# A change to a kernel

A Trainium2 kernel in raw Bass. Each change is traced through the code before it is run; then its result is given, and at the end why.

## The inputs

From the reference program:

~~~python
kernel_name = 'mk_conv_seq_d4_conv_nchw512_r4_0f64cb'
~~~

The reference program's inputs, by name, type and shape:

~~~text
x: float32 [8, 128, 32, 32]
L0_conv_gn_w: float32 [128]
L0_conv_gn_b: float32 [128]
L0_conv_qkv_w: float32 [384, 128]
L0_conv_qkv_b: float32 [384]
L0_conv_proj_w: float32 [128, 128]
L0_conv_proj_b: float32 [128]
L1_conv_gamma: float32 [128]
L1_conv_beta: float32 [128]
L1_conv_w_qkv: float32 [384, 128]
L1_conv_b_qkv: float32 [384]
L1_conv_w_proj: float32 [128, 128]
L1_conv_b_proj: float32 [128]
L2_conv_gn_gamma: float32 [128]
L2_conv_gn_beta: float32 [128]
L2_conv_wq: float32 [128, 128]
L2_conv_bq: float32 [128]
L2_conv_wk: float32 [128, 128]
L2_conv_bk: float32 [128]
L2_conv_wv: float32 [128, 128]
L2_conv_bv: float32 [128]
L2_conv_wp: float32 [128, 128]
L2_conv_bp: float32 [128]
L3_conv_gamma: float32 [128]
L3_conv_beta: float32 [128]
L3_conv_wq: float32 [128, 128]
L3_conv_bq: float32 [128]
L3_conv_wk: float32 [128, 128]
L3_conv_bk: float32 [128]
L3_conv_wv: float32 [128, 128]
L3_conv_bv: float32 [128]
L3_conv_wo: float32 [128, 128]
L3_conv_bo: float32 [128]
~~~

## The kernel

This version passes the check below. Parts that the changes do not touch are left out, as marked.

~~~python
from contextlib import ExitStack
import concourse.bass as bass
from concourse import mybir
ALU = mybir.AluOpType
ACT = mybir.ActivationFunctionType
AX = mybir.AxisListType
F32 = mybir.dt.float32
BF16 = mybir.dt.bfloat16
F32R = mybir.dt.float32r
P = 128
T = 1024
B = 8
HALF = 512
TILES = T // P
GROUP = 4
HEADS = 8
CH = P // HEADS
QUAD = 4
TERMS = 6
KS = TERMS * CH
KM = KS + 3
W_Q, W_K, W_V, W_GAMMA, W_BETA, W_BQ, W_BK = 0, P, 2 * P, 3 * P, 3 * P + 1, 3 * P + 2, 3 * P + 3
NG = 3 * P + 4
W_P, W_BP, W_BV = NG, NG + P, NG + P + 1
NO = P + 1
NW = NG + NO + 1
def set_up_constants(nc, pool, gmat, ident, ready):
    nc.gpsimd.memset(gmat[:, :], 1.0 / GROUP).then_inc(ready, 1)
    pool.wait_ge(ready, 1)
    blocks = gmat[:, :].rearrange("p (g r) -> p g r", r=GROUP)
    nc.gpsimd.affine_select(out=blocks, in_=blocks, compare_op=ALU.is_ge, fill=0.0, base=0,
                            pattern=[[-GROUP, P // GROUP], [0, GROUP]], channel_multiplier=1).then_inc(ready, 1)
    pool.wait_ge(ready, 2)
    nc.gpsimd.affine_select(out=blocks, in_=blocks, compare_op=ALU.is_ge, fill=0.0, base=GROUP - 1,
                            pattern=[[GROUP, P // GROUP], [0, GROUP]], channel_multiplier=-1).then_inc(ready, 1)
    nc.gpsimd.memset(ident[:, :], 0.0).then_inc(ready, 1)
    pool.wait_ge(ready, 4)
    nc.gpsimd.affine_select(out=ident[:, :], in_=ident[:, :], compare_op=ALU.not_equal, fill=1.0, base=0,
                            pattern=[[-1, P]], channel_multiplier=1).then_inc(ready, 1)
def combine_weights(nc, to, wg):
    nc.tensor.matmul(to[:, P:2 * P], wg[:, W_V:W_V + P], wg[:, W_P:W_P + P], start=True, stop=True)
    nc.tensor.matmul(to[:, 2 * P:3 * P], wg[:, W_BV:W_BV + 1].to_broadcast([P, P]), wg[:, W_P:W_P + P], start=True, stop=True)
class Own:
    def __init__(self, eng, sem):
        self.eng, self.sem, self.n = eng, sem, 0
    def mark(self, instruction):
        instruction.then_inc(self.sem, 1)
        self.n += 1
    def wait(self):
        self.eng.wait_ge(self.sem, self.n)
    def done(self, instruction):
        self.mark(instruction)
        self.wait()
    def drain(self):
        self.eng.sem_inc(self.sem, -self.n)
        self.n = 0
def many_heads(nc, ctx0, kept, x, w, bv, out):
    EPS = 1e-5
    NEXT_EPS = 1e-6
    GROUPS = 2 * TILES
    UNITS = QUAD * TILES
    MH = UNITS // 2
    LEAD = 12
    AVG, K0, K1, MAX1, Q0, Q1, V0, V1, MAX0, O0, O1 = 0, 3, 4, 5, 6, 7, 8, 11, 13, 14, 15
    STATS = 8
    PAIRS = 2 * B // 2
    BANKS = 3
    STEP = 2 * UNITS
    CONSTS = 6
    def bank(n):
        return n % STEP % BANKS if n % STEP < STEP - 1 else 1
    def last_in_bank(n):
        return next(m for m in range(n - 1, n - 5, -1) if bank(m) == bank(n))
    ctx = ExitStack()
    with ctx:
        def sb(name, shape, dt=F32):
            return ctx.enter_context(nc.sbuf_tensor("h_" + name, shape, dt))
        def psum(name, shape):
            return ctx.enter_context(nc.psum_tensor("h_" + name, shape, F32))
        def sem(name):
            return ctx0.enter_context(nc.semaphore("h_" + name))
        qrep = [sb(f"qrep{i}", [P, 2, HEADS, HALF], BF16) for i in range(2)]
        krep = [sb(f"krep{i}", [P, HEADS, T], BF16) for i in range(2)]
        vT = [sb(f"vT{i}", [P, TILES, HEADS, 32]) for i in range(2)]
        probs = [sb(f"probs{i}", [P, QUAD, HALF]) for i in range(2)]
        x_in = sb("x_in", [P, T])
        wg = sb("wg", [P, NW])
        bvb = sb("bvb", [P, P])
        h = sb("h", [P, T])
        parts = {"q": sb("qp", [P, 3, T], BF16), "k": sb("kp", [P, 3, T], BF16)}
        rest = sb("rest", [P, T])
        full, av, num, den, rden, rrep, attn, x_res, wo, gmat, ident, exponent, den_dram, rden_dram = (
            kept[name] for name in ("full", "av", "num", "den", "rden", "rrep", "attn", "x_res", "wo", "gmat", "ident",
                                    "exponent", "den_dram", "rden_dram"))
        y = sb("y", [P, T])
        half_nmax = sb("half_nmax", [P, 2, UNITS])
        nmax = sb("nmax", [P, UNITS])
        nrest = sb("nrest", [P, MH])
        nparts = [sb(f"nparts{i}", [P, 3, MH], BF16) for i in range(2)]
        mrow = [sb(f"mrow{i}", [3 * MH, P], BF16) for i in range(2)]
        bst = sb("bst", [P, 2, 6])
        mv = sb("mv", [P, 2])
        st2 = sb("st2", [P, 2])
        gs = sb("gs", [P, 2])
        co = sb("co", [P, 6])
        s_ps = [psum(f"s_ps{i}", [P, HALF]) for i in range(BANKS)]
        st_ps = [psum(f"st_ps{i}", [P, HALF]) for i in range(BANKS)]
        pv_ps = psum("pv", [P, HALF])
        misc = psum("misc", [P, HALF])
        misc_bf = misc[:, :].bitcast(BF16)
        consts = sem("consts")
        ones = sem("ones")
        kq_full = sem("kq_full")
        max_done = sem("max_done")
        scores_ready = sem("scores_ready")
        st_ready = sem("st_ready")
        exp_done = sem("exp_done")
        pv_done = sem("pv_done")
        pv_free = sem("pv_free")
        misc_act = sem("misc_act")
        misc_dve = sem("misc_dve")
        misc_for_act = sem("misc_for_act")
        misc_for_dve = sem("misc_for_dve")
        stats_ready = sem("stats_ready")
        coef_ready = sem("coef_ready")
        scale_ready = sem("scale_ready")
        h_ready = sem("h_ready")
        evacuated = sem("evacuated")
        parts_ready = sem("parts_ready")
        parts_free = sem("parts_free")
        rep_ready = sem("rep_ready")
        nmax_ready = sem("nmax_ready")
        nparts_ready = sem("nparts_ready")
        mrow_dma = sem("mrow_dma")
        av_ready = sem("av_ready")
        av_free = sem("av_free")
        o_in = sem("o_in")
        den_ready = sem("den_ready")
        rden_ready = sem("rden_ready")
        attn_ready = sem("attn_ready")
        y_ready = sem("y_ready")
        g_in = sem("g_in")
        rep_dma, load_dma, av_dma, den_dma, store_dma = (
            sem(n) for n in ("rep_dma", "load_dma", "av_dma", "den_dma", "store_dma"))
        act_own, dve_own, pool_own = sem("act_own"), sem("dve_own"), sem("pool_own")
        block = ctx.enter_context(nc.Block())
        def split_parts(engine, own, which):
            tt, whole, (lead, middle, last) = engine.tensor_tensor, full[which][:, :], (parts[which][:, p, :] for p in range(3))
            own.mark(tt(middle, whole, lead, ALU.subtract))
            own.done(tt(rest[:, :], whole, lead, ALU.subtract))
            own.done(tt(last, rest[:, :], middle, ALU.subtract))
        @block.sync
        def _(sp):
            def load_g(row, layer, columns=NG):
                sp.dma_start(x_in[:, :], row).then_inc(load_dma, 16)
                sp.dma_start(wg[:, 0:columns], w[layer, :, 0:columns]).then_inc(load_dma, 16)
                sp.dma_start(bvb[:, :], bv[layer, :, :].to_broadcast([P, P])).then_inc(load_dma, 16)
            def replicate(par, u, rows=None):
                sp.wait_ge(parts_ready, 2 * u + 1)
                for term, part in enumerate((0, 1, 2, 0, 1, 0)):
                    sp.dma_start(krep[par][term * CH:(term + 1) * CH, :, :], parts["k"][:, part, :]).then_inc(rep_dma, 16)
                sp.wait_ge(parts_ready, 2 * u + 2)
                if rows is not None:
                    sp.wait_ge(mrow_dma, 16 * rows)
                for term, part in enumerate((0, 0, 0, 1, 1, 2)):
                    for th in range(2):
                        sp.dma_start(qrep[par][term * CH:(term + 1) * CH, th, :, :],
                                     parts["q"][:, part, th * HALF:(th + 1) * HALF]).then_inc(rep_dma, 16)
                sp.wait_ge(rep_dma, 16 * 3 * TERMS)
                sp.sem_inc(rep_dma, -16 * 3 * TERMS)
                sp.sem_inc(rep_ready, 1)
                sp.sem_inc(parts_free, 1)
            load_g(x[0, :, :], 0)
            sp.wait_ge(load_dma, 48)
            sp.sem_inc(load_dma, -48)
            sp.sem_inc(g_in, 1)
            replicate(0, 0)
            sp.sem_inc(parts_ready, -2)
            sp.wait_ge(y_ready, 1)
            sp.sem_inc(y_ready, -1)
            load_g(x[1, :, :], 0)
            sp.wait_ge(load_dma, 48)
            sp.sem_inc(load_dma, -48)
            sp.sem_inc(g_in, 1)
            def last_output(row):
                kept["gather"](sp, 1, av_dma)
                sp.dma_start(x_res[:, :], row).then_inc(load_dma, 16)
                sp.wait_ge(av_dma, 16 * 2 * (QUAD + 1))
                sp.sem_inc(av_dma, -16 * 2 * (QUAD + 1))
                sp.sem_inc(av_free, 1)
                sp.dma_start(den[:, :], den_dram.rearrange("h (p t) -> (h p) t", p=CH)).then_inc(den_dma, 16)
                sp.wait_ge(den_dma, 16)
                sp.sem_inc(den_dma, -16)
                sp.sem_inc(den_ready, 1)
            def spread():
                sp.dma_start(rden_dram.rearrange("h (p t) -> (h p) t", p=CH), rden[:, :]).then_inc(den_dma, 16)
                sp.wait_ge(den_dma, 16)
                sp.dma_start(rrep[:, :], rden_dram.rearrange("h (a t) -> h a t", a=1).to_broadcast([HEADS, CH, T])).then_inc(den_dma, 16)
                sp.wait_ge(load_dma, 16)
                sp.sem_inc(load_dma, -16)
                sp.wait_ge(den_dma, 32)
                sp.sem_inc(den_dma, -32)
                sp.sem_inc(o_in, 1)
            def image(n):
                return x[n, :, :] if n < B else out[n % B, :, :]
            def body(pair, first=False, last=False):
                for u in range(2):
                    i = 2 * pair + u
                    if first and u == 0:
                        sp.sem_inc(av_ready, 1)
                        sp.sem_inc(rden_ready, 1)
                    else:
                        sp.wait_ge(av_ready, 2 * u + 1)
                        last_output(image(i - 1))
                        sp.wait_ge(rden_ready, u + 1)
# ... lines 216 to 219 left out
                    if not (first and u == 0):
                        sp.dma_start(out[(i + B - 1) % B, :, :], y[:, :]).then_inc(store_dma, 16)
                        sp.wait_ge(store_dma, 16)
                        sp.sem_inc(store_dma, -16)
                    loads = 4
                    if last and u == 1:
                        loads = 1
                    else:
                        load_g(image(i + 2), (i + 2) // B, NW if last else NG)
                    sp.dma_start(wo[:, :], w[i // B, :, W_P:W_P + NO]).then_inc(load_dma, 16)
                    sp.wait_ge(load_dma, 16 * loads)
                    sp.sem_inc(load_dma, -16 * loads)
                    sp.sem_inc(g_in, 1)
                    sp.wait_ge(av_ready, 2 * u + 2)
                    kept["gather"](sp, 0, av_dma)
                if not last:
                    sp.sem_inc(parts_ready, -4)
# ... lines 237 to 239 left out
            for pair in range(PAIRS):
                body(pair, pair == 0, pair == PAIRS - 1)
            sp.wait_ge(av_dma, 16 * (QUAD + 1))
        @block.gpsimd
        def _(pool):
            own = Own(pool, pool_own)
            set_up_constants(nc, pool, gmat, ident, consts)
            nc.gpsimd.memset(exponent[:, :], -0.5).then_inc(consts, 1)
            pool.wait_ge(consts, CONSTS)
            def coefficients(u):
                pool.wait_ge(coef_ready, u + 1)
                tt = nc.gpsimd.tensor_tensor
                own.done(tt(co[:, 4:5], co[:, 1:2], exponent[:, :], ALU.pow))
                own.done(tt(co[:, 2:3], co[:, 4:5], wg[:, W_GAMMA:W_GAMMA + 1], ALU.mult))
                own.done(tt(co[:, 5:6], gs[:, 0:1], co[:, 2:3], ALU.mult))
                own.done(tt(co[:, 3:4], wg[:, W_BETA:W_BETA + 1], co[:, 5:6], ALU.subtract))
                pool.sem_inc(scale_ready, 1)
            def split(n, which):
                pool.wait_ge(evacuated, n)
                split_parts(nc.gpsimd, own, which)
                pool.sem_inc(parts_ready, 1)
            def normalise(n):
                pool.wait_ge(o_in, n)
                nc.gpsimd.tensor_tensor(attn[:, :], num[:, :], rrep[:, :], ALU.mult).then_inc(attn_ready, 1)
            def split_max(n, th):
                pool.wait_ge(nmax_ready, n)
                new, to = nmax[:, th * MH:(th + 1) * MH], nparts[th]
                own.done(nc.gpsimd.tensor_scalar(to[:, 0, :], new, 1.0, None, ALU.mult))
                own.done(nc.gpsimd.tensor_tensor(nrest[:, :], new, to[:, 0, :], ALU.subtract))
                own.done(nc.gpsimd.tensor_scalar(to[:, 1, :], nrest[:, :], 1.0, None, ALU.mult))
                own.done(nc.gpsimd.tensor_tensor(to[:, 2, :], nrest[:, :], to[:, 1, :], ALU.subtract))
                pool.sem_inc(nparts_ready, 1)
            coefficients(0)
            for par in range(2):
                own.done(nc.gpsimd.memset(krep[par][KS:KM, :, :], 1.0))
                own.done(nc.gpsimd.memset(vT[par][:, :, :, CH:32], 1.0))
            pool.sem_inc(ones, 1)
            pool.sem_inc(coef_ready, -1)
# ... lines 278 to 304 left out
        def _(dve):
            own = Own(dve, dve_own)
            def statistics(part):
                if part < 2:
                    own.mark(nc.vector.bn_stats(bst[:, part, :], x_in[:, part * HALF:(part + 1) * HALF]))
                elif part == 2:
                    own.wait()
                    own.mark(nc.vector.bn_aggr(mv[:, :], bst[:, :, :]))
                else:
                    own.wait()
                    own.mark(nc.vector.tensor_copy(st2[:, 0:1], mv[:, 0:1]))
                    nc.vector.scalar_tensor_tensor(out=st2[:, 1:2], in0=mv[:, 0:1], scalar=mv[:, 0:1], in1=mv[:, 1:2],
                                                   op0=ALU.mult, op1=ALU.add).then_inc(stats_ready, 1)
            def coefficients(n, eps=EPS, of_next=False):
                dve.wait_ge(misc_for_dve, n)
                own.done(nc.vector.tensor_copy(gs[:, :], misc[:, 0:2]))
                if of_next:
                    own.done(nc.vector.tensor_copy(kept["value_weights"][:, :], misc[:, P:3 * P]))
                dve.sem_inc(misc_dve, 1)
                own.done(nc.vector.scalar_tensor_tensor(out=co[:, 0:1], in0=gs[:, 0:1], scalar=gs[:, 0:1],
                                                        in1=gs[:, 1:2], op0=ALU.mult, op1=ALU.subtract))
                nc.vector.tensor_scalar(co[:, 1:2], co[:, 0:1], -1.0, eps, ALU.mult, ALU.add).then_inc(coef_ready, 1)
            def values(n, par, c, of_next=False):
                dve.wait_ge(misc_for_dve, n)
                if of_next:
                    nc.vector.tensor_tensor(
                        full["v"][:, c * HALF:(c + 1) * HALF].rearrange("p (s c) -> p s c", s=4),
                        misc[:, :].rearrange("p (s c) -> p s c", s=4),
                        kept["value_weights"][:, P:2 * P].rearrange("p (a c) -> p a c", a=1).to_broadcast([P, 4, P]),
                        ALU.add).then_inc(misc_dve, 1)
                    return
                nc.vector.tensor_tensor(
                    vT[par][:, 4 * c:4 * c + 4, :, 0:CH],
                    misc[:, :].rearrange("p (s h c) -> p s h c", s=4, h=HEADS),
                    bvb[:, :].rearrange("p (a h c) -> p a h c", a=1, h=HEADS).to_broadcast([P, 4, HEADS, CH]),
                    ALU.add).then_inc(misc_dve, 1)
            def invert(n):
                dve.wait_ge(den_ready, n)
                nc.vector.reciprocal(rden[:, :], den[:, :]).then_inc(rden_ready, 1)
            def output(n, c, nothing=False):
                dve.wait_ge(misc_for_dve, n)
                if not nothing:
                    own.done(nc.vector.scalar_tensor_tensor(
                        out=y[:, c * HALF:(c + 1) * HALF], in0=misc[:, :], scalar=wo[:, P:P + 1],
                        in1=x_res[:, c * HALF:(c + 1) * HALF], op0=ALU.add, op1=ALU.add))
                dve.sem_inc(misc_dve, 1)
                dve.sem_inc(y_ready, 1)
            def maximum(n, unit, offset=0):
                for c in range(2):
                    dve.wait_ge(scores_ready, 2 * (n + offset) + c + 1)
                    reduce = nc.vector.tensor_reduce(half_nmax[:, c, unit:unit + 1], s_ps[bank(2 * n + c)][:, :],
                                                     AX.X, ALU.max, negate=True)
                    if unit % MH != MH - 1 or c == 0:
                        reduce.then_inc(max_done, 1)
                    else:
                        own.done(reduce)
                        dve.sem_inc(max_done, 1)
                        half = slice(unit + 1 - MH, unit + 1)
                        nc.vector.tensor_tensor(nmax[:, half], half_nmax[:, 0, half], half_nmax[:, 1, half],
                                                ALU.min).then_inc(nmax_ready, 1)
            dve.wait_ge(g_in, 1)
            for part in range(4):
                statistics(part)
            coefficients(1)
            for n, which in enumerate(("k", "q")):
# ... lines 370 to 372 left out
            values(2, 0, 0)
            dve.wait_ge(misc_for_dve, 3)
            own.done(nc.vector.tensor_tensor(
                vT[0][:, 4:8, :, 0:CH], misc[:, :].rearrange("p (s h c) -> p s h c", s=4, h=HEADS),
                bvb[:, :].rearrange("p (a h c) -> p a h c", a=1, h=HEADS).to_broadcast([P, 4, HEADS, CH]), ALU.add))
            dve.sem_inc(misc_dve, 1)
            dve.sem_inc(y_ready, 1)
            dve.sem_inc(misc_for_dve, -3)
            for unit in range(2 * LEAD):
                maximum(unit - 2 * LEAD, unit, 2 * LEAD)
            dve.sem_inc(scores_ready, -4 * LEAD)
            dve.wait_ge(g_in, 2)
            for part in range(4):
                statistics(part)
            own.wait()
            dve.sem_inc(g_in, -2)
            own.drain()
            def body(first=False, last=False):
                for s in range(4):
                    u = s // 2
                    no_output = first and u == 0
                    for k in range(GROUPS):
                        if s % 2 == 0:
                            base = 5 * u
                            if k == AVG + 1:
                                coefficients(base + 1, *((NEXT_EPS, True) if last and u == 1 else ()))
                            if k == 5:
                                if no_output:
                                    dve.sem_inc(den_ready, 1)
                                else:
                                    invert(u + 1)
                            if k == V0 + 1:
                                values(base + 2, 1 - u, 0, last and u == 1)
                            if k == V1 + 1:
                                values(base + 3, 1 - u, 1, last and u == 1)
                            if k == O0 + 1:
                                output(base + 4, 0, no_output)
                        for unit in (2 * k, 2 * k + 1):
                            if s % 2 == 1 and unit % 2 == 1 and STATS <= k < STATS + 4 and not (last and s == 3):
                                if k == STATS:
                                    dve.wait_ge(g_in, u + 1)
                                statistics(k - STATS)
                            if not (last and s == 3 and unit + 2 * LEAD >= UNITS):
                                maximum(UNITS * s + unit, (unit + 2 * LEAD) % UNITS)
                    if s % 2 == 0:
                        output(5 * u + 5, 1, no_output)
                if last:
                    dve.sem_inc(scores_ready, 4 * LEAD)
                if not last:
                    dve.sem_inc(g_in, -2)
                dve.sem_inc(misc_for_dve, -10)
                dve.sem_inc(den_ready, -2)
                dve.sem_inc(scores_ready, -4 * STEP)
                own.drain()
            for pair in range(PAIRS):
                body(pair == 0, pair == PAIRS - 1)
        @block.scalar
        def _(act):
            own = Own(act, act_own)
            def evacuate(n, which, c, hold=False):
                act.wait_ge(misc_for_act, n)
                bias = wg[:, W_BQ:W_BQ + 1] if which == "q" else wg[:, W_BK:W_BK + 1]
                cols = slice(c * HALF, (c + 1) * HALF)
                own.mark(nc.scalar.activation(full[which][:, cols], misc[:, :], ACT.Identity, bias=bias))
            def leading(which, c):
                cols = slice(c * HALF, (c + 1) * HALF)
                own.mark(nc.scalar.copy(parts[which][:, 0, cols], full[which][:, cols]))
            def normalise(c):
                cols = slice(c * HALF, (c + 1) * HALF)
                nc.scalar.activation(h[:, cols], x_in[:, cols], ACT.Identity, bias=co[:, 3:4],
                                     scale=co[:, 2:3]).then_inc(h_ready, 1)
            def max_rows(n, th):
                act.wait_ge(misc_for_act, n)
                own.mark(nc.scalar.copy(mrow[th][:, :], misc_bf[0:3 * MH, 0:P]))
            def send_max_rows(step, th):
                own.wait()
                act.sem_inc(misc_act, 1)
                par, quad = step // 2 % 2, step % 2
                act.dma_start(qrep[par][KS:KM, th, quad * QUAD:(quad + 1) * QUAD, :],
                              mrow[th][:, :]).then_inc(mrow_dma, 16)
            def sums(n, quad, th):
                act.wait_ge(pv_done, n + 2)
                own.mark(nc.scalar.copy(av[quad][:, th * HALF:(th + 1) * HALF], pv_ps[:, :]))
            act.wait_ge(scale_ready, 1)
            act.sem_inc(scale_ready, -1)
            normalise(0)
            normalise(1)
            for n, (which, c) in enumerate((("k", 0), ("k", 1), ("q", 0), ("q", 1))):
                evacuate(n + 1, which, c)
                own.wait()
                act.sem_inc(misc_act, 1)
                leading(which, c)
                own.wait()
                if c == 1:
                    act.sem_inc(kq_full, 1)
            max_rows(5, 0)
            send_max_rows(0, 0)
            act.sem_inc(misc_for_act, -5)
            own.drain()
            def body(first=False, last=False):
                for s in range(4):
                    u, quad = s // 2, s % 2
                    base = 8 * u + 6 * quad
                    order = [MAX1, MAX0] if quad else [K0, K1, MAX1, Q0, Q1, MAX0]
                    if last and s == 3:
                        order = [MAX1]
                    for k in range(GROUPS):
                        g = GROUPS * s + k
                        act.wait_ge(pv_done, g + 1)
                        sums_due = k % TILES == 1 and not (first and g == 1)
                        if sums_due:
                            if k > TILES and quad == 0:
                                if first and u == 0:
                                    act.sem_inc(av_free, 1)
                                act.wait_ge(av_free, u + 1)
                            sums(g - 1, quad if k > TILES else 1 - quad, 0 if k > TILES else 1)
                        for j in range(QUAD):
                            n = QUAD * g + j
                            act.wait_ge(st_ready, n + 1)
                            nc.scalar.activation(probs[g % 2][:, j, :], st_ps[bank(n)][:, :], ACT.Exp,
                                                 scale=1.0 / CH ** 0.5).then_inc(exp_done, 1)
                            if j == 0 and sums_due:
                                own.wait()
# ... lines 496 to 504 left out
                                    own.wait()
                                    act.sem_inc(misc_act, 1)
                            if quad == 0 and not (last and u == 1):
                                if j == 1 and k - 1 in (K0, K1, Q0, Q1):
                                    leading("k" if k - 1 in (K0, K1) else "q", int(k - 1 in (K1, Q1)))
                                if j == 3 and k - 1 in (K1, Q1):
                                    own.wait()
                                    act.sem_inc(evacuated, 1)
                            if j % 2 == 1 and k == K0 - 1 and quad == 0:
                                if j == 1:
                                    act.wait_ge(scale_ready, u + 1)
                                normalise(j // 2)
                        if k in order:
                            n = base + order.index(k) + 1
                            if k in (MAX0, MAX1):
                                max_rows(n, 1 if k == MAX1 else 0)
                            else:
                                if k == K0:
                                    act.wait_ge(parts_free, u + 1)
                                evacuate(n, "k" if k in (K0, K1) else "q", int(k in (K1, Q1)))
                if not last:
                    act.sem_inc(misc_for_act, -16)
                act.sem_inc(pv_done, -4 * GROUPS)
                act.sem_inc(st_ready, -4 * GROUPS * QUAD)
                act.sem_inc(av_free, -2)
                act.sem_inc(scale_ready, -2)
                act.sem_inc(parts_free, -2)
                own.drain()
            for pair in range(PAIRS):
                body(pair == 0, pair == PAIRS - 1)
            act.wait_ge(pv_done, 2)
            own.done(nc.scalar.copy(av[1][:, HALF:T], pv_ps[:, :]))
        @block.tensor
        def _(pe):
            def project(c, column, ready):
                in_columns(misc, wg[:, column:column + P], h[:, c * HALF:(c + 1) * HALF]).then_inc(ready, 1)
            def project_values(c, of_next=False):
                weights = kept["value_weights"][:, 0:P] if of_next else wg[:, W_V:W_V + P]
                for n in range(4):
                    t = 4 * c + n
                    product = in_columns(misc[:, n * P:(n + 1) * P], h[:, t * P:(t + 1) * P], weights)
                product.then_inc(misc_for_dve, 1)
            def project_output(c):
                in_columns(misc, wo[:, 0:P], attn[:, c * HALF:(c + 1) * HALF]).then_inc(misc_for_dve, 1)
            def average():
                nc.tensor.matmul(misc[:, 0:2], gmat[:, :], st2[:, :], start=True, stop=True).then_inc(misc_for_dve, 1)
            def transpose_max(th):
                nc.tensor.transpose(misc_bf[0:3 * MH, 0:P], nparts[th][:, :, :].rearrange("p a b -> p (a b)"),
                                    ident[:, :]).then_inc(misc_for_act, 1)
            def group_products(step, k):
                par, quad = step // 2, step % 2
                for j in range(QUAD):
                    product = nc.tensor.matmul(pv_ps[32 * j:32 * j + 32, :], vT[par][:, k % TILES, quad * QUAD + j, :],
                                               probs[k % 2][:, j, :], start=(k % TILES == 0),
                                               stop=(k % TILES == TILES - 1))
                return product
            def in_columns(to, stationary, moving):
                for j in range(P // 32):
                    columns = slice(32 * j, 32 * j + 32)
                    product = nc.tensor.matmul(to[columns, :], stationary[:, columns], moving, start=True, stop=True)
                return product
            def row_scores(n, par, quad, unit, c):
                th, head, tile = unit // MH, quad * QUAD + unit % MH // (TILES // 2), unit % (TILES // 2)
                in_columns(s_ps[bank(n)], qrep[par][0:KS, th, head, tile * P:(tile + 1) * P],
                           krep[par][0:KS, head, c * HALF:(c + 1) * HALF]).then_inc(scores_ready, 1)
            pe.sem_inc(pv_done, 2)
            pe.sem_inc(exp_done, QUAD)
            pe.sem_inc(pv_free, 1)
            pe.wait_ge(consts, 3)
            pe.wait_ge(stats_ready, 1)
            average()
            pe.wait_ge(misc_dve, 1)
            pe.wait_ge(h_ready, 2)
            project(0, W_K, misc_for_act)
            pe.wait_ge(misc_act, 1)
            project(1, W_K, misc_for_act)
            pe.wait_ge(misc_act, 2)
            project(0, W_Q, misc_for_act)
            pe.wait_ge(misc_act, 3)
            project(1, W_Q, misc_for_act)
            pe.wait_ge(misc_act, 4)
            project_values(0)
            pe.wait_ge(misc_dve, 2)
            project_values(1)
            pe.wait_ge(misc_dve, 3)
            pe.wait_ge(rep_ready, 1)
            for unit in range(2 * LEAD):
                for c in range(2):
                    n = 2 * unit + c - 4 * LEAD
                    if last_in_bank(n) >= -4 * LEAD:
                        pe.wait_ge(max_done, last_in_bank(n) + 1 + 4 * LEAD)
                    row_scores(n, 0, 0, unit, c)
                if unit == MH + 3:
                    pe.wait_ge(nparts_ready, 1)
                    transpose_max(0)
# ... lines 600 to 609 left out
            def body(first=False, last=False):
                for s in range(4):
# ... lines 612 to 614 left out
                    def products(k):
                        g = GROUPS * s + k
                        pe.wait_ge(exp_done, QUAD * (g + 2))
                        if k % TILES == 0:
                            pe.wait_ge(pv_free, 2 * s + k // TILES + 1)
                        group_products((s if k >= 0 else s - 1) % 4, k % GROUPS).then_inc(pv_done, 1)
                    def in_shared_bank(k):
# ... lines 622 to 639 left out
                        elif k == AVG:
                            pe.wait_ge(misc_act, a + 1)
                            pe.wait_ge(stats_ready, u + 1)
                            if last and u == 1:
                                combine_weights(nc, misc, wg)
                            average()
                        elif k == K0:
                            pe.wait_ge(misc_dve, d + 1)
                            pe.wait_ge(h_ready, 2 * (u + 1))
                            project(0, W_K, misc_for_act)
                        elif k == K1:
                            pe.wait_ge(misc_act, a + 2)
                            project(1, W_K, misc_for_act)
                        elif k == Q0:
                            pe.wait_ge(misc_act, a + 4)
                            project(0, W_Q, misc_for_act)
                        elif k == Q1:
                            pe.wait_ge(misc_act, a + 5)
                            project(1, W_Q, misc_for_act)
                        elif k == V0:
                            pe.wait_ge(misc_act, a + 6)
# ... lines 661 to 664 left out
                        elif k == O0:
                            pe.wait_ge(misc_act, a + 7)
                            if first and u == 0:
                                pe.sem_inc(attn_ready, 1)
                                pe.sem_inc(misc_for_dve, 1)
                            else:
                                pe.wait_ge(attn_ready, u + 1)
# ... lines 672 to 678 left out
                    def m_unit(unit, half):
                        of_next, m = divmod(unit + 2 * LEAD, UNITS)
                        ms = s + of_next
                        if last and ms == 4:
                            return
                        n = STEP * s + 2 * unit + half
                        pe.wait_ge(max_done, last_in_bank(n) + 1 + 4)
                        if m == 0 and half == 0 and ms % 2 == 0:
                            pe.wait_ge(rep_ready, u + 1)
                        row_scores(n, ms // 2 % 2, ms % 2, m, half)
                    for k in range(GROUPS):
                        th, st = k // TILES, k % TILES
                        if st == 0:
                            pe.wait_ge(mrow_dma, 16 * (2 * s + th + 1))
                        for j in range(QUAD):
                            n = QUAD * (GROUPS * s + k) + j
                            head = quad * QUAD + j
                            pe.wait_ge(exp_done, last_in_bank(n) + 1 + QUAD)
                            in_columns(st_ps[bank(n)], krep[par][0:KM, head, st * P:(st + 1) * P],
                                       qrep[par][0:KM, th, head, :]).then_inc(st_ready, 1)
                            if j == 2 and not (first and n < QUAD):
                                products(k - 1)
# ... lines 701 to 720 left out
def one_head(nc, ctx0, kept, w, bv, out):
    EPS = 1e-6
    SCALE = float(P) ** -0.5
    HT = TILES // 2
    PAIRS = 2 * B // 2
    BODY = 2 * TILES
    STATS = 3
    PLACES = {"avg": (0, 1), "k0": (1, 2), "k1": (2, 2), "q0": (3, 2), "v0": (5, 1),
              "q1": (6, 2), "v1": (7, 1)}
    FIRST_PLACES = dict(PLACES, o0=(3, 0), o1=(4, 1))
    FOR_ACT = ("k0", "k1", "q0", "q1")
    HI, LO = 0, 1
    def shared_bank(first, last):
        places, number, before = [], {}, {}
# ... lines 735 to 747 left out
    with ctx:
        def sb(name, shape, dt=F32):
            return ctx.enter_context(nc.sbuf_tensor("o_" + name, shape, dt))
        def psum(name, shape):
            return ctx.enter_context(nc.psum_tensor("o_" + name, shape, F32))
        def sem(name):
            return ctx0.enter_context(nc.semaphore("o_" + name))
# ... lines 755 to 765 left out
        ident = sb("ident", [P, P])
        bst = sb("bst", [P, 2, 6])
        mv = sb("mv", [P, 2])
        st2 = sb("st2", [P, 2])
        gs = sb("gs", [P, 2])
        co = sb("co", [P, 6])
        gmat, exponent = kept["gmat"], kept["exponent"]
# ... lines 773 to 779 left out
        misc = psum("misc", [P, HALF])
# ... lines 781 to 786 left out
        store_dma = sem("store_dma")
# ... lines 788 to 801 left out
        misc_for_act = sem("misc_for_act")
        misc_for_dve = sem("misc_for_dve")
# ... lines 804 to 820 left out
        def _(sp):
            def load_weights(par, layer):
                sp.dma_start(wg[par][:, :], w[layer, :, :]).then_inc(w_dma[par], 16)
# ... lines 824 to 827 left out
            sp.wait_ge(rows_dma, 16 * (QUAD + 1))
            sp.dma_start(kept["den"][:, :], kept["den_dram"].rearrange("h (p t) -> (h p) t", p=CH)).then_inc(rows_dma, 16)
            sp.wait_ge(rows_dma, 16 * (QUAD + 2))
            sp.sem_inc(den_ready, 1)
            sp.wait_ge(rden_ready, 1)
            sp.dma_start(kept["rden_dram"].rearrange("h (p t) -> (h p) t", p=CH), kept["rden"][:, :]).then_inc(rows_dma, 16)
            sp.wait_ge(rows_dma, 16 * (QUAD + 3))
            sp.dma_start(kept["rrep"][:, :], kept["rden_dram"].rearrange("h (a t) -> h a t", a=1).to_broadcast([HEADS, CH, T])).then_inc(rows_dma, 16)
            sp.wait_ge(rows_dma, 16 * (QUAD + 4))
            sp.sem_inc(rrep_ready, 1)
# ... lines 838 to 857 left out
            for c in range(2):
                sp.wait_ge(y_ready, c + 1)
                cols = slice(c * HALF, (c + 1) * HALF)
                sp.dma_start(out[B - 1, :, cols], y[:, cols]).then_inc(store_dma, 16)
            sp.wait_ge(store_dma, 32)
        @block.gpsimd
        def _(pool):
            own = Own(pool, pool_own)
            nc.gpsimd.tensor_scalar(ident[:, :], kept["ident"][:, :], 1.0, None, ALU.mult).then_inc(consts, 1)
            def coefficients(n, par):
                pool.wait_ge(coef_ready, n)
                tt = nc.gpsimd.tensor_tensor
                own.done(tt(co[:, 4:5], co[:, 1:2], exponent[:, :], ALU.pow))
                own.done(tt(co[:, 2:3], co[:, 4:5], wg[par][:, W_GAMMA:W_GAMMA + 1], ALU.mult))
                own.done(tt(co[:, 5:6], gs[:, 0:1], co[:, 2:3], ALU.mult))
                tt(co[:, 3:4], wg[par][:, W_BETA:W_BETA + 1], co[:, 5:6], ALU.subtract).then_inc(scale_ready, 1)
            def split(source, hi, lo, ready):
                own.done(nc.gpsimd.tensor_copy(hi, source))
                nc.gpsimd.tensor_tensor(lo, source, hi.bitcast(F32), ALU.subtract).then_inc(ready, 1)
            def split_kq(n, operand, name, c):
                pool.wait_ge(kq_full, n)
                cols = slice(c * HALF, (c + 1) * HALF)
                split(full[name][:, cols], operand[:, HI, cols], operand[:, LO, cols], kq_parts)
            def split_v(par, c):
                tiles = slice(c * HT, (c + 1) * HT)
                split(full["v"][:, c * HALF:(c + 1) * HALF].rearrange("p (s c) -> p s c", s=HT),
                      vT[par][:, HI, tiles, :], vT[par][:, LO, tiles, :], v_parts)
# ... lines 885 to 901 left out
            def body(first=False, last=False):
                for u in range(2 - last):
                    stage_g(u, 1 - u, finish=first and u == 0)
                if not last:
                    pool.sem_inc(coef_ready, -2)
                    pool.sem_inc(kq_full, -8)
                    pool.sem_inc(v_full, -4)
                own.drain()
# ... lines 910 to 914 left out
        def _(dve):
            own = Own(dve, dve_own)
            def statistics(part):
                if part < 2:
                    own.mark(nc.vector.bn_stats(bst[:, part, :], x_in[:, part * HALF:(part + 1) * HALF]))
                    return
                own.wait()
                if part == 2:
                    own.mark(nc.vector.bn_aggr(mv[:, :], bst[:, :, :]))
                else:
                    own.done(nc.vector.tensor_copy(st2[:, 0:1], mv[:, 0:1]))
                    nc.vector.scalar_tensor_tensor(out=st2[:, 1:2], in0=mv[:, 0:1], scalar=mv[:, 0:1], in1=mv[:, 1:2],
                                                   op0=ALU.mult, op1=ALU.add).then_inc(stats_ready, 1)
            def coefficients(n):
                dve.wait_ge(misc_for_dve, n)
                own.done(nc.vector.tensor_copy(gs[:, :], misc[:, 0:2]))
                own.done(nc.vector.scalar_tensor_tensor(out=co[:, 0:1], in0=gs[:, 0:1], scalar=gs[:, 0:1],
                                                        in1=gs[:, 1:2], op0=ALU.mult, op1=ALU.subtract))
                nc.vector.tensor_scalar(co[:, 1:2], co[:, 0:1], -1.0, EPS, ALU.mult, ALU.add).then_inc(coef_ready, 1)
                own.done(nc.vector.tensor_copy(value_weights[:, :], misc[:, P:3 * P]))
                dve.sem_inc(misc_dve, 1)
            def values(n, c):
                dve.wait_ge(misc_for_dve, n)
                own.done(nc.vector.tensor_tensor(
                    full["v"][:, c * HALF:(c + 1) * HALF].rearrange("p (s c) -> p s c", s=HT),
                    misc[:, :].rearrange("p (s c) -> p s c", s=HT),
                    value_weights[:, P:2 * P].rearrange("p (a c) -> p a c", a=1).to_broadcast([P, HT, P]), ALU.add))
                dve.sem_inc(misc_dve, 1)
                dve.sem_inc(v_full, 1)
                if c == 1:
                    dve.sem_inc(w_used, 1)
            def output(source, c):
                own.done(nc.vector.scalar_tensor_tensor(
                    out=y[:, c * HALF:(c + 1) * HALF], in0=source, scalar=wo[:, P:P + 1],
                    in1=x_res[:, c * HALF:(c + 1) * HALF], op0=ALU.add, op1=ALU.add))
                dve.sem_inc(y_ready, 1)
            def layer_1_output(n, c):
                dve.wait_ge(misc_for_dve, n)
                output(misc[:, :], c)
                dve.sem_inc(misc_dve, 1)
            def finish(n, c):
                dve.wait_ge(half_ready, n)
                output(attn[:, c * HALF:(c + 1) * HALF], c)
            def maximum(n, tile):
                dve.wait_ge(s_ready, n)
                b = tile % 2
                own.done(nc.vector.tensor_reduce(nmax[:, b:b + 1], s_ps[b][:, :, :], AX.XY, ALU.max, negate=True))
                nc.vector.tensor_scalar(bias[:, b:b + 1], nmax[:, b:b + 1], SCALE, None, ALU.mult).then_inc(bias_ready, 1)
            def invert(n, tile):
                dve.wait_ge(exp_ready, n)
                b = tile % 2
                nc.vector.reciprocal(rinv[:, b:b + 1], rsum[:, b:b + 1]).then_inc(rinv_ready, 1)
            def rests(m):
                for bank in range(2):
                    dve.wait_ge(hi_ready, 2 * m + bank + 1)
                    to = (slice(None), slice(bank * HT, (bank + 1) * HT), slice(m % HT * P, (m % HT + 1) * P))
                    pt = pT[m // HT % 2]
                    nc.vector.tensor_tensor(pt[:, LO, :, :][to], t_ps[bank][:, :, :],
                                            pt[:, HI, :, :][to].bitcast(F32), ALU.subtract).then_inc(t_free, 1)
            def split_rest(n, operand, name):
                dve.wait_ge(hi_of_first, n)
                nc.vector.tensor_tensor(operand[:, LO, :], full[name][:, :], operand[:, HI, :].bitcast(F32),
                                        ALU.subtract).then_inc(kq_parts, 2)
# ... lines 978 to 1040 left out
        def _(act):
            own = Own(act, act_own)
            def normalise(c):
                cols = slice(c * HALF, (c + 1) * HALF)
                own.mark(nc.scalar.activation(h[:, cols], x_in[:, cols], ACT.Identity, bias=co[:, 3:4],
                                              scale=co[:, 2:3]))
            def normalised():
                normalise(0)
                normalise(1)
                own.wait()
                act.sem_inc(h_ready, 1)
                act.sem_inc(x_used, 1)
            def evacuate(n, name, c, par):
                act.wait_ge(misc_for_act, n)
                column = W_BK if name == "k" else W_BQ
                own.done(nc.scalar.activation(full[name][:, c * HALF:(c + 1) * HALF], misc[:, :], ACT.Identity,
                                              bias=wg[par][:, column:column + 1]))
                act.sem_inc(misc_act, 1)
                act.sem_inc(kq_full, 1)
            def exponentials(n, tile):
                act.wait_ge(bias_ready, n)
                b = tile % 2
                nc.scalar.activation(probs[b][:, :], s_ps[b][:, :, :], ACT.Exp, bias=bias[:, b:b + 1], scale=SCALE,
                                     accum_out=rsum[:, b:b + 1]).then_inc(exp_ready, 1)
            def divide(n, tile):
                act.wait_ge(rinv_ready, n)
                b = tile % 2
                nc.scalar.activation(probs[b][:, :], probs[b][:, :], ACT.Copy, scale=rinv[:, b:b + 1]).then_inc(p_ready, 1)
            def products(n, c):
                act.wait_ge(pv_ready, n)
                own.done(nc.scalar.copy(attn[:, c * HALF:(c + 1) * HALF], pv_ps[:, :]))
                act.sem_inc(pv_free, 1)
                act.sem_inc(half_ready, 1)
            for operand, name in ((k[0], "k"), (q[0], "q")):
                nc.scalar.copy(operand[:, HI, :], full[name][:, :]).then_inc(hi_of_first, 1)
            exponentials(1, 0)
            divide(1, 0)
# ... lines 1078 to 1116 left out
        def _(pe):
            def project(par, c, column):
                nc.tensor.matmul(misc[:, :], wg[par][:, column:column + P], h[:, c * HALF:(c + 1) * HALF],
                                 start=True, stop=True).then_inc(misc_for_act, 1)
            def project_values(c):
                for n in range(4):
                    t = 4 * c + n
                    last = nc.tensor.matmul(misc[:, n * P:(n + 1) * P], h[:, t * P:(t + 1) * P],
                                            value_weights[:, 0:P], start=True, stop=True)
                last.then_inc(misc_for_dve, 1)
            def project_output(c):
                nc.tensor.matmul(misc[:, :], wo[:, 0:P], attn[:, c * HALF:(c + 1) * HALF],
                                 start=True, stop=True).then_inc(misc_for_dve, 1)
            def average():
                nc.tensor.matmul(misc[:, 0:2], gmat[:, :], st2[:, :], start=True, stop=True).then_inc(misc_for_dve, 1)
            def split_product(to, stationary, moving, start=True, stop=True):
                pairs = ((HI, HI), (HI, LO), (LO, HI))
                for n, (a, b) in enumerate(pairs):
                    last = nc.tensor.matmul(to, stationary(a), moving(b), start=start and n == 0,
                                            stop=stop and n == len(pairs) - 1)
                return last
            def scores(par, n):
                tile = n % TILES
                for c in range(2):
                    last = split_product(s_ps[n % 2][:, c, :],
                                         lambda part: q[par][:, part, tile * P:(tile + 1) * P],
                                         lambda part: k[par][:, part, c * HALF:(c + 1) * HALF])
                last.then_inc(s_ready, 1)
            def products(half, quarter):
                for st in (2 * quarter, 2 * quarter + 1):
                    last = split_product(pv_ps[:, :], lambda part: vT[half // 2 % 2][:, part, st, :],
                                         lambda part: pT[half % 2][:, part, st, :],
                                         start=(st == 0), stop=(st == TILES - 1))
                if quarter == 3:
                    last.then_inc(pv_ready, 1)
# ... lines 1152 to 1229 left out
    def column(a):
        return np.asarray(a).reshape(P, 1)
    stack, rows = [], []
# ... lines 1233 to 1256 left out
def keep(nc, ctx):
    def sb(name, shape, dt=F32):
        return ctx.enter_context(nc.sbuf_tensor(name, shape, dt))
    kept = {
# ... lines 1261 to 1270 left out
        "gmat": sb("gmat", [P, P]),
        "ident": sb("ident", [P, P], BF16),
        "exponent": sb("exponent", [P, 1]),
        "den_dram": nc.dram_tensor("den_dram", (HEADS, T), F32).ap(),
        "rden_dram": nc.dram_tensor("rden_dram", (HEADS, T), F32).ap(),
    }
    def gather(sp, quad, done):
        rows = kept["av"][quad]
        sp.dma_start(kept["den_dram"][quad * QUAD:(quad + 1) * QUAD, :], rows[CH:P:32, :]).then_inc(done, 16)
        for j in range(QUAD):
            to = (quad * QUAD + j) * CH
            sp.dma_start(kept["num"][to:to + CH, :], rows[32 * j:32 * j + CH, :]).then_inc(done, 16)
    kept["gather"] = gather
    return kept
def program(nc, x, w, bv, out):
    with ExitStack() as ctx:
        kept = keep(nc, ctx)
        many_heads(nc, ctx, kept, x, w, bv, out)
        one_head(nc, ctx, kept, w, bv, out)
def kernel(**inputs):
# ... lines 1291 to 1297 left out
    args = [nc.dram_tensor(name, a.shape, F32, kind="ExternalInput").ap() for name, a in arrays.items()]
    out = nc.dram_tensor("out_dram", (B, P, T), F32, kind="ExternalOutput").ap()
# ... lines 1300 to 1303 left out
~~~

## The check

Each version is built for the chip and then run in the instruction-level simulator with its race detector on. The run must end, and the outputs must be finite and agree with the reference within bounds. A version can fail by a data race, a semaphore race, a deadlock, NaN or inf, wrong values, a read of memory that it has not written, or a refusal by the build. The simulator fills memory that was never written with NaN and refuses most reads of bytes that still belong to an earlier tile. The race detector takes semaphore waits and drains, with what follows from them, as order. Queue order serves between TensorE's matmuls and transposes, except in the row-tile case below; on another engine it does not order a compute instruction's write after an earlier compute instruction's read, whatever the distance. It also counts as data races, when nothing orders them, two engines on one PSUM bank and 32-partition quadrant, reads included; two matmuls from different row tiles of one tiling mode into one bank and quadrant; and two Pool instructions in which different Q7 cores both read or both write the same 16 partitions, the cores being counted from each operand's start partition. A wait on an engine's compute instruction covers its earlier compute instructions. Most reads of SBUF or PSUM bytes last written under another tensor's name are refused, padding included.

## Change 1, to the kernel above

~~~diff
--- before.py
+++ after.py
@@ -107,7 +107,6 @@
         st_ps = [psum(f"st_ps{i}", [P, HALF]) for i in range(BANKS)]
         pv_ps = psum("pv", [P, HALF])
         misc = psum("misc", [P, HALF])
-        misc_bf = misc[:, :].bitcast(BF16)
         consts = sem("consts")
         ones = sem("ones")
         kq_full = sem("kq_full")
@@ -156,16 +155,23 @@
                 sp.dma_start(wg[:, 0:columns], w[layer, :, 0:columns]).then_inc(load_dma, 16)
                 sp.dma_start(bvb[:, :], bv[layer, :, :].to_broadcast([P, P])).then_inc(load_dma, 16)
             def replicate(par, u, rows=None):
+                copies = 0
+                def copy(to, source, in_flight):
+                    nonlocal copies
+                    if rows is not None and copies >= in_flight:
+                        sp.wait_ge(rep_dma, 16 * (copies + 1 - in_flight))
+                    sp.dma_start(to, source).then_inc(rep_dma, 16)
+                    copies += 1
                 sp.wait_ge(parts_ready, 2 * u + 1)
                 for term, part in enumerate((0, 1, 2, 0, 1, 0)):
-                    sp.dma_start(krep[par][term * CH:(term + 1) * CH, :, :], parts["k"][:, part, :]).then_inc(rep_dma, 16)
+                    copy(krep[par][term * CH:(term + 1) * CH, :, :], parts["k"][:, part, :], 2)
                 sp.wait_ge(parts_ready, 2 * u + 2)
-                if rows is not None:
-                    sp.wait_ge(mrow_dma, 16 * rows)
                 for term, part in enumerate((0, 0, 0, 1, 1, 2)):
+                    if term == 3 and rows is not None:
+                        sp.wait_ge(mrow_dma, 16 * rows)
                     for th in range(2):
-                        sp.dma_start(qrep[par][term * CH:(term + 1) * CH, th, :, :],
-                                     parts["q"][:, part, th * HALF:(th + 1) * HALF]).then_inc(rep_dma, 16)
+                        copy(qrep[par][term * CH:(term + 1) * CH, th, :, :],
+                             parts["q"][:, part, th * HALF:(th + 1) * HALF], 4)
                 sp.wait_ge(rep_dma, 16 * 3 * TERMS)
                 sp.sem_inc(rep_dma, -16 * 3 * TERMS)
                 sp.sem_inc(rep_ready, 1)
@@ -443,7 +449,7 @@
                                      scale=co[:, 2:3]).then_inc(h_ready, 1)
             def max_rows(n, th):
                 act.wait_ge(misc_for_act, n)
-                own.mark(nc.scalar.copy(mrow[th][:, :], misc_bf[0:3 * MH, 0:P]))
+                own.mark(nc.scalar.copy(mrow[th][:, :], misc[0:3 * MH, 0:P]))
             def send_max_rows(step, th):
                 own.wait()
                 act.sem_inc(misc_act, 1)
@@ -547,10 +553,13 @@
             def project_output(c):
                 in_columns(misc, wo[:, 0:P], attn[:, c * HALF:(c + 1) * HALF]).then_inc(misc_for_dve, 1)
             def average():
-                nc.tensor.matmul(misc[:, 0:2], gmat[:, :], st2[:, :], start=True, stop=True).then_inc(misc_for_dve, 1)
+                in_columns(misc[:, 0:2], gmat[:, :], st2[:, :]).then_inc(misc_for_dve, 1)
             def transpose_max(th):
-                nc.tensor.transpose(misc_bf[0:3 * MH, 0:P], nparts[th][:, :, :].rearrange("p a b -> p (a b)"),
-                                    ident[:, :]).then_inc(misc_for_act, 1)
+                rows = nparts[th][:, :, :].rearrange("p a b -> p (a b)")
+                for first in range(0, 3 * MH, 32):
+                    some = slice(first, min(first + 32, 3 * MH))
+                    product = nc.tensor.matmul(misc[some, 0:P], rows[:, some], ident[:, :], start=True, stop=True)
+                product.then_inc(misc_for_act, 1)
             def group_products(step, k):
                 par, quad = step // 2, step % 2
                 for j in range(QUAD):
~~~

### Trace

1. The diff, hunk by hunk.
 - Hunk 1 drops `misc_bf`, the BF16 view of the PSUM tensor `misc`.
 - Hunk 2 puts the 18 copies of `replicate` behind a helper `copy`. With `rows` given, the helper waits on `rep_dma` at intermediate counts. The `mrow_dma` wait moves from before the q copies to before term 3. Buffers are `krep[par]`, `qrep[par]`, `parts`.
 - Hunk 3 makes `max_rows` read fp32 `misc[0:48, 0:P]` into bf16 `mrow[th]`.
 - Hunk 4 makes `average` four 32-column matmuls through `in_columns`, and `transpose_max` two plain matmuls against `ident`, into `misc[0:32]` and `misc[32:48]`.

2. Hunk 1: does anything printed still name `misc_bf`? The two printed users were `max_rows` and `transpose_max`, and both are rewritten. Parts of `body` and `in_shared_bank` are left out, and no guess is made about them. No printed line fails.

3. Hunk 4, `transpose_max`, shapes. `UNITS = 4*8 = 32`, `MH = 16`, so `3 * MH = 48`. `range(0, 48, 32)` gives 0 and 32, so `some` is 0:32 and then 32:48. `rows` is `[128, 48]` bf16; `rows[:, 0:32]` is K=128, M=32, and the second slice is K=128, M=16. The moving operand `ident` is `[128,128]` bf16, so N=128. Outputs are 512 bytes per partition in one bank, starting at partitions 0 and 32, both legal column tiles. TensorE writes fp32 to PSUM, and both operands are bf16. Legal.

4. Hunk 4, `transpose_max`, values. out[m, n] = sum over p of rows[p, m] * ident[p, n] = rows[n, m], with every other product zero. `set_up_constants` fills the whole of `ident`, and `pe.wait_ge(consts, 3)` appears in print while the constants reach 5 with `ident`. Is `ident` ready at PE's first transpose? It comes after `pe.wait_ge(nparts_ready, 1)`. Pool's `split_max` does that increment, after `pool.wait_ge(consts, CONSTS)` with 6 increments. Ready. The bf16 value is exact in fp32, and the ScalarE copy back to bf16 is exact too.

5. Completion of the two matmuls: only the second carries `then_inc(misc_for_act, 1)`. The Trainium skill page on TensorE says that matmuls complete in program order, so the last one's increment covers the first. Both use all 128 rows, so no two row tiles meet in one bank. `max_rows` reads partitions 0:48 and columns 0:128, exactly the bytes just written. Closed.

6. `average`: `in_columns(misc[:, 0:2], gmat, st2)` runs j=0..3, each with `to[32j:32j+32, :]`, `stationary[:, 32j:32j+32]` and the `[128, 2]` moving operand. The four outputs cover 128 partitions by 2 columns, and the increment sits on the fourth. In the last pair `combine_weights` has just filled `misc` columns P:3P. Do four `start=True` writes damage them? `first_mm` clears bits and not data, and nothing accumulates on those columns afterwards, so `value_weights` still reads the right numbers. `dve.wait_ge(misc_for_dve, n)` counts the same single increment.

7. Hunk 2, the moved wait. What did `sp.wait_ge(mrow_dma, 16 * rows)` protect? ACT's DMA writes `qrep[par][KS:KM]`, partitions 96 to 98; the replication writes term*16 up to 96, so the partitions are disjoint. Could the q copies now overwrite bytes that PE still reads from the image before? They still follow `sp.wait_ge(parts_ready, 2 * u + 2)`. That needs Pool's split of q, after ACT's `evacuated`, after `misc_for_act` from PE's `project(1, W_Q, ...)` at k = 7. PE's reads of the other parity in the step before are earlier on its queue, so that chain covers them. The exact caller is in left-out lines, but the printed chain does not depend on the moved wait. The wait is still made before `rep_ready`, so the total is intact.

8. Hunk 2, the first call. `replicate(0, 0)` has `rows=None`, so `copy` never waits. 18 DMAs are issued, then `wait_ge(rep_dma, 288)` with 18 * 16 = 288. Unambiguous.

9. Hunk 2, a call with `rows` given, run by hand. The calls that pass it lie in the left-out lines of `body`; the parameter has no other purpose. `rep_dma` starts at 0.
 - copies=0 and copies=1: no wait, DMA 0 and DMA 1 issued; both write `krep`, both carry +16 on `rep_dma`, neither waited for.
 - copies=2: `sp.wait_ge(rep_dma, 16 * (2 + 1 - 2))` = 16.
 - copies=3: waits for 32 with DMAs 0, 1, 2 issued.
 - copies=5: waits for 64 with five issued.
 - copies=6, first q copy, `in_flight` 4: waits for 48, already passed.
 - copies=8: waits for 80 with eight issued, total 128 possible.
 - copies=17: waits for 224 with seventeen issued, total 272 possible.
 - End: waits for 288, everything issued.

10. Which increment satisfies the wait for 16? DMA 0 and DMA 1 are both outstanding on one queue. Could queue order make it DMA 0's? The Trainium skill page on DMA says that completion is not FIFO per issuing engine. It also says that two DMAs in flight sharing one semaphore let a count be filled by the later one's early engines. So 16 can be met by DMA 0, by DMA 1, or by a mixture of their per-engine increments. The same holds for 32 at copies=3 (any two of three) and for 80 at copies=8.

11. Does the ambiguity harm data? No consumer relies on the intermediate counts; the `rep_ready` increment follows 288, so `krep` and `qrep` are whole for PE. The destinations are disjoint and `parts_free` also comes after 288. Hence no data race and no wrong value follow. The check however names a wait that different increments can meet as a fault in itself, and this one is met by unordered increments on every such schedule.

12. Do other printed waits take such a form? `load_dma`, `av_dma`, `den_dma`, `rows_dma` and `store_dma` are each waited for at the full total of what is outstanding. The intermediate count is new here.

13. Deadlock: each wait asks for at most what is already issued (16 of 32, 224 of 272), so it always ends. The moved `mrow_dma` wait holds SP only behind the first six q copies.

14. Weighing: the PSUM hunks close on matmul completion order and on fp32 exactness. The throttle waits on `rep_dma` are the fault, from the first replication with `rows`, in the first pair. The forecast is a semaphore race at `wait_ge(rep_dma, 16)` with two DMAs in flight. The doubt left is whether the detector treats DMAs of one queue as incrementing in order.

Verdict before the run: it fails with a semaphore race (chance of passing: 22 in 100).

### Result

The version failed with a semaphore race.

~~~text
SemaphoreRace: SP (I-97) waits for semaphore $132 h_rep_dma >= 16, which can be met by SP (I-94) (incremented it to 16) and also by SP (I-95) (incremented it to 32): on hardware the wait may pass after either.
~~~

## Trying a fix

Step 10 found this fault: the wait I-97 on `h_rep_dma >= 16` is the one at `copies=2`, and I-94 and I-95 are copies 0 and 1, unordered. A repair needs a limit whose waits ask for every copy issued so far; batches give that without new semaphores.

~~~diff
--- before.py
+++ after.py
@@ -159,6 +159,6 @@
                 def copy(to, source, in_flight):
                     nonlocal copies
-                    if rows is not None and copies >= in_flight:
-                        sp.wait_ge(rep_dma, 16 * (copies + 1 - in_flight))
+                    if rows is not None and copies > 0 and copies % in_flight == 0:
+                        sp.wait_ge(rep_dma, 16 * copies)
                     sp.dma_start(to, source).then_inc(rep_dma, 16)
                     copies += 1
~~~

The waits now come at copies 2 and 4, then 8, 12 and 16, for 32, 64, 128, 192 and 256, each the full total issued; later increments are ordered after the wait. At most two k copies, and at most four copies in all, are in flight, and the last wait stays 288. No semaphore is added and no deadlock appears. The doubt left is a fault the first one hid, in the moved `mrow_dma` wait or the PSUM hunks. Chance of passing: 83 in 100.

The patched version passed the check.

The check found no semaphore or data race in the patched version, which was not run on a chip. The try was too strict in saying that a repair needs waits for every copy issued so far: with alternating semaphores, each wait need ask only for the copies issued on its own semaphore. The patch cures the fault and keeps both limits, two k copies and four in all. It gives up the sliding window: at a batch's end SP waits for all outstanding copies. Matching I-94 and I-95 to copies 0 and 1 rests on calls in left-out lines. No hunk was tested alone.

## Why change 1 failed

The deciding rule agrees with the Trainium skill's DMA page: completion is not FIFO per issuing engine, and two DMAs sharing a semaphore can fill a count together. The passing kernel waited on `rep_dma` only once per call of `replicate`, for 16 * 3 * TERMS = 288, with all 18 copies issued.

On a chip the wait can indeed pass early. Yet in the printed lines nothing consumes the intermediate counts, so only the number in flight would vary; this was not run.

The trace in hindsight. The forecast before the first run was right. Steps 9 and 10 decided it, with the exact wait of 16 while two DMAs were outstanding; step 11 holds in finding no data harm in the printed lines. Step 9's "already passed" for the wait for 48 at copies=6 is right, since copies=5 had waited for 64. Step 9 rested on left-out callers that pass `rows`, and the message bears out such a call. Step 7 argued the moved `mrow_dma` wait from a printed chain; the patched version keeps that wait and passes. The result settles step 14's doubt: DMAs of one queue are not taken as incrementing in order.

To carry over. When DMAs are throttled by waits on a shared semaphore, compare each wait's value with the total already issued on it: a smaller value can be met by different DMAs unless the increments it does not count are ordered after the wait or after the increments it counts. Where they are not, issue in batches and wait for the full total, or alternate semaphores and wait for each one's full total.
